# A change to a kernel

A Trainium2 kernel in Tile. Each change is traced through the code before it is run; then its result is given, and at the end why.

## The inputs

From the reference program:

~~~python
kernel_name = 'mk_sandwich_d1_jaxref_r2_b403cd'
_drawn_inputs = setup_inputs
def setup_inputs(seed: int=0):
    np.random.seed(seed)
    _w = jnp.asarray
    def _L0_attn_setup():
        import jax, jax.numpy as jnp
        import numpy as np
        H = 16
        W = 64
        NEG = -1000000000.0
        def _neighborhood(t, nb):
            tp = jnp.pad(t, ((0, 0), (W, W), (0, 0), (0, 0)))
            idx = jnp.arange(nb)[:, None] * W + jnp.arange(3 * W)[None, :]
            return tp[:, idx]
        key = jax.random.key(seed)
        k0, k1, k2 = jax.random.split(key, 3)
        B, N, C = (2, 2048, 512)
        x = jax.random.normal(k0, (B, N, C), dtype=jnp.float32)
        w_qkv = jax.random.normal(k1, (C, 3 * C), dtype=jnp.float32) * 0.02
        w_out = jax.random.normal(k2, (C, C), dtype=jnp.float32) * 0.02
        b_out = jnp.zeros((C,), dtype=jnp.float32)
        return {'x': x, 'w_qkv': w_qkv, 'w_out': w_out, 'b_out': b_out}
    _L0_attn_in = _L0_attn_setup()
    def _L0_ffn_setup():
        import jax, jax.numpy as jnp
        import numpy as np
        B, N, D = (4, 1024, 512)
        SPARSITY = 0.01
        key = jax.random.key(seed)
        k1, k2, k3 = jax.random.split(key, 3)
        x = jax.random.normal(k1, (B, N, D), dtype=jnp.float32)
        spatial = jax.random.normal(k2, (D, D), dtype=jnp.float32) * 0.02
        freq = jnp.fft.fft(spatial, axis=-1)
        k = int(D * SPARSITY)
        mag = jnp.abs(freq)
        kth = jax.lax.top_k(mag, k)[0][:, -1:]
        w_sparse = jnp.where(mag >= kth, freq, 0.0 + 0j)
        bias = jax.random.normal(k3, (D,), dtype=jnp.float32) * 0.01
        return {'x': x, 'w_freq_real': jnp.real(w_sparse).astype(jnp.float32), 'w_freq_imag': jnp.imag(w_sparse).astype(jnp.float32), 'bias': bias}
    _L0_ffn_in = _L0_ffn_setup()
    _d = {'L0_attn_x': _L0_attn_in['x'], 'L0_attn_w_qkv': _L0_attn_in['w_qkv'], 'L0_attn_w_out': _L0_attn_in['w_out'], 'L0_attn_b_out': _L0_attn_in['b_out'], 'L0_ffn_w_freq_real': _L0_ffn_in['w_freq_real'], 'L0_ffn_w_freq_imag': _L0_ffn_in['w_freq_imag'], 'L0_ffn_bias': _L0_ffn_in['bias']}
    _x0 = _d['L0_attn_x']
    _d['L0_attn_x'] = jax.random.normal(jax.random.fold_in(jax.random.key(seed), 1), (2, 8192, 512), dtype=_x0.dtype)
    del _x0
    return _d
def setup_inputs(seed=0):
    import zlib
    import numpy as np
    out = dict(_drawn_inputs(seed))
    spreads = {'L0_attn_b_out': (0.0, 0.1)}
    factors = {'L0_ffn_bias': 8.0}
    for name, (base, spread) in spreads.items():
        noise = np.random.default_rng([zlib.crc32(name.encode()), seed]).standard_normal(out[name].shape)
        drawn = base * np.exp(spread * noise) if base else spread * noise
        out[name] = jnp.asarray(drawn.astype(out[name].dtype))
    for name, factor in factors.items():
        out[name] = (out[name] * factor).astype(out[name].dtype)
    return out
~~~

## The kernel

This version passes the check below.

~~~python
import math
from collections import defaultdict
from contextlib import ExitStack
import numpy as np
import concourse.bass as bass
import concourse.tile as tile
from concourse import mybir
from concourse.masks import make_identity
from concourse._compat import with_exitstack
F32 = mybir.dt.float32
F32R = mybir.dt.float32r
AF = mybir.ActivationFunctionType
ALU = mybir.AluOpType
AX = mybir.AxisListType
P = 128
H = 16
W = 64
HALF = W // 2
EPS = 1e-5
MASKED = -1e30
LOWEST = -3e38
TB = 512
NB = TB // P
WIN = P + W
@with_exitstack
def kernel_body(
    ctx: ExitStack,
    tc: tile.TileContext,
    x: bass.AP,
    w_qkv: bass.AP,
    w_out: bass.AP,
    b_out: bass.AP,
    f_bias: bass.AP,
    xt: bass.AP,
    quads: bass.AP,
    edge_rows: bass.AP,
    edge_cols: bass.AP,
    dft: bass.AP,
    masks: bass.AP,
    fold: bass.AP,
    out: bass.AP,
):
    nc = tc.nc
    B, N, C = x.shape
    DH = C // H
    KC = C // P
    R = P // DH
    NCHUNK = N // TB
    NG = N // W
    SCALE = DH**-0.5
    K0 = NG
    BACK = P - HALF
    KW = NG + BACK + TB + HALF
    const = ctx.enter_context(tc.tile_pool(name="const", bufs=1))
    dram = ctx.enter_context(tc.tile_pool(name="dram", bufs=1, space=bass.MemoryType.DRAM))
    ident = const.tile([P, P], F32, name="ident")
    make_identity(nc, ident)
    identr = const.tile([P, P], F32R, name="identr")
    nc.vector.tensor_copy(identr, ident)
    neghalf = const.tile([P, NB], F32, name="neghalf")
    nc.gpsimd.memset(neghalf, -0.5)
    qkd = [[dram.tile([4, P, N], F32, name=f"qkd_{b}_{c}") for c in range(KC)] for b in range(B)]
    kgd = [dram.tile([KC, 2, P, NG], F32, name=f"kgd_{b}") for b in range(B)]
    vd = [dram.tile([N, C], F32, name=f"vd_{b}") for b in range(B)]
    attd = [dram.tile([KC, 2, P, N], F32, name=f"attd_{b}") for b in range(B)]
    wfd = dram.tile([C, C], F32, name="wfd")
    def passes(ps, pairs):
        terms = []
        for (wh, wl), (mh, ml) in pairs:
            terms += [(wh, mh), (wh, ml), (wl, mh)]
        for i, (w, m) in enumerate(terms):
            nc.tensor.matmul(ps, w, m, start=(i == 0), stop=(i == len(terms) - 1))
    def mean_rstd(pool, mv, n, name):
        r = pool.tile([P, NB], F32, tag="rstd", name=f"rstd_{name}", bufs=6)
        nc.gpsimd.tensor_scalar_add(r[:, :n], mv[:, :, 1], EPS)
        nc.gpsimd.tensor_tensor(r[:, :n], r[:, :n], neghalf[:, :n], ALU.pow)
        return r
    def stats(pool, mv, src, name):
        bs = pool.tile([P, 6], F32, tag="bs", name=f"bs_{name}", bufs=4)
        nc.vector.bn_stats(bs, src)
        nc.vector.bn_aggr(mv, bs)
    order = [(b, n) for b in range(B) for n in range(NCHUNK)]
    NK = len(order)
    units = [(b, n, c) for b, n in order for c in range(KC)]
    NU = len(units)
    ctx.enter_context(tc.manual_schedule())
    early = ctx.enter_context(ExitStack())
    early_ps = ctx.enter_context(ExitStack())
    ps_s = early_ps.enter_context(tc.tile_pool(name="ps_s", bufs=3, space=bass.MemoryType.PSUM))
    ks, qbufs, zd = [], [], []
    fixed, QS, MX = {}, {}, {}
    def inside(u):
        return 0 <= u < NU
    def heads(ap):
        return ap.rearrange("(r d) t -> d r t", d=DH)
    def key_query_tiles(pool, which):
        if "fold" not in fixed:
            fixed["fold"] = pool.tile([P, KW], F32, name="fold_f")
            nc.sync.dma_start(out=fixed["fold"][96:P, :], in_=fold)
        t = fixed["fold"]
        for c in which:
            k = pool.tile([P, R, KW], F32R, name=f"ks_{c}")
            q = pool.tile([P, R, TB], F32R, name=f"qs_{c}")
            nc.gpsimd.memset(q[96:P].bitcast(F32), 0.0)
            nc.vector.tensor_copy(k[96:P], t[96:P, :].unsqueeze(1).to_broadcast([P - 96, R, KW]))
            ks.append(k)
            qbufs.append(q)
    def early_tiles(kp):
        mask = fixed["mask"] = kp.tile([P, 3, WIN], F32, name="mask")
        nc.sync.dma_start(out=mask, in_=masks.rearrange("v q k -> q v k"))
        key_query_tiles(kp, (0, 1))
        zd.append(dram.tile([4, R, TB], F32, name="zd"))
        nc.sync.dma_start(out=zd[0], in_=qbufs[0][96 : 96 + 4].bitcast(F32))
    def load_unit(u, g):
        if not inside(u):
            return
        b, n, c = units[u]
        qs = QS[u] = qbufs[u % len(qbufs)]
        lo, hi = n * TB - BACK, (n + 1) * TB + HALF
        a, z = max(lo, 0), min(hi, N)
        if g == 0:
            nc.sync.dma_start(out=qs[96 : 96 + 4].bitcast(F32), in_=zd[0])
            if a > lo:
                nc.gpsimd.memset(ks[c][0:96, :, K0 : K0 + a - lo].bitcast(F32), 0.0)
            if z < hi:
                nc.gpsimd.memset(ks[c][0:96, :, K0 + z - lo : KW].bitcast(F32), 0.0)
        q, k = [(0, 2), (0, 3), (1, 2)][g]
        rows = slice(g * DH, (g + 1) * DH)
        nc.sync.dma_start(out=qs[rows].bitcast(F32), in_=heads(qkd[b][c][q, :, n * TB : (n + 1) * TB]))
        nc.sync.dma_start(
            out=ks[c][rows, :, K0 + a - lo : K0 + z - lo].bitcast(F32), in_=heads(qkd[b][c][k, :, a:z])
        )
        if n == 0:
            nc.sync.dma_start(out=ks[c][rows, :, 0:NG].bitcast(F32), in_=heads(kgd[b][c, k - 2]))
    def scores(u, i):
        b, n, c = units[u]
        j, r = divmod(i, R)
        if i == 0:
            MX[u] = fixed["wk"].tile([P, NB, 2, R], F32, tag="mx", name=f"mx_{u}", bufs=3)
        mx = MX[u]
        ps = ps_s.tile([P, NB, P], F32, tag="s", name=f"s_{u}_{i}").rearrange("p j q -> p (j q)")
        ps = ps[:, 0 : 2 * WIN].rearrange("p (i w) -> p i w", i=2)
        k = ks[c][:, r, :]
        both = bass.AP(tensor=k.tensor, offset=k.offset, ap=[k.ap[0], [K0 + W + j * P, 2], [1, WIN]])
        nc.tensor.matmul(ps, QS[u][:, r, j * P : (j + 1) * P], both, start=True, stop=True)
        nc.vector.tensor_reduce(mx[:, j, 0, r : r + 1], ps[:, 0, 0:NG], AX.X, ALU.max)
        variant = 0 if n == 0 and j == 0 else 2 if n == NCHUNK - 1 and j == NB - 1 else 1
        junk = fixed["wk"].tile([P, WIN], F32, tag="junk", name=f"junk_{u}_{i}")
        nc.vector.tensor_tensor_reduce(
            junk, ps[:, 1, :], fixed["mask"][:, variant, :], 1.0, LOWEST, ALU.add, ALU.max, mx[:, j, 1, r : r + 1]
        )
    def negate(u):
        mx = MX.pop(u)
        mm = fixed["wk"].tile([P, NB, 2, 2 * R], F32R, tag="mm", name=f"mm_{u}")
        flat = mx.rearrange("p j g r -> p j (g r)")
        nc.vector.tensor_scalar_mul(mm[:, :, 0], flat, -1.0)
        nc.vector.scalar_tensor_tensor(mm[:, :, 1], flat, -1.0, mm[:, :, 0], ALU.mult, ALU.subtract)
        MX[u] = mm
    def maxima(u):
        mm = MX.pop(u)
        pool, tag = (ps_s, "s") if u == 0 else (fixed["ps_n"], "n")
        pm = pool.tile([P, NB, P], F32, tag=tag, name=f"pm_{u}")[0 : 4 * R]
        for j in range(NB):
            nc.tensor.matmul(pm[:, j], mm[:, j].rearrange("p i k -> p (i k)"), identr, start=True, stop=True)
        mr = fixed["wk"].tile([4 * R, TB], F32R, tag="mr", name=f"mr_{u}", bufs=1)
        nc.scalar.copy(mr, pm.rearrange("k j q -> k (j q)"))
        MX[u] = mr
    def store_maxima(u):
        md = dram.tile([4 * R, TB], F32, tag="md", name=f"md_{u}", bufs=3)
        nc.sync.dma_start(out=md, in_=MX.pop(u).bitcast(F32))
        MX[u] = md
    def fold_maxima(u):
        nc.sync.dma_start(
            out=QS[u][96 : 96 + 4].bitcast(F32), in_=MX.pop(u).rearrange("(k r) t -> k r t", r=R)
        )
    with ExitStack() as cx:
        wp = cx.enter_context(tc.tile_pool(name="wp", bufs=1))
        ld = cx.enter_context(tc.tile_pool(name="ld", bufs=2))
        ps_t = cx.enter_context(tc.tile_pool(name="ps_t", bufs=1, space=bass.MemoryType.PSUM))
        ps_m = cx.enter_context(tc.tile_pool(name="ps_m", bufs=4, space=bass.MemoryType.PSUM))
        wh = wp.tile([P, KC, 3 * C], F32R, name="wh")
        wl = wp.tile([P, KC, 3 * C], F32R, name="wl")
        xs, raw, spread, xT, kgs = {}, {}, {}, {}, {}
        def load_x(k):
            if k < NK:
                b, n = order[k]
                xs[k] = ld.tile([P, NB, C], F32, tag="x", name=f"x_{k}", bufs=1)
                nc.sync.dma_start(
                    out=xs[k], in_=x[b, n * TB : (n + 1) * TB, :].rearrange("(j p) c -> p j c", p=P)
                )
        def load_xt(k):
            if k < NK:
                b, n = order[k]
                raw[k] = ld.tile([P, KC, TB], F32, tag="xt", name=f"xt_{k}")
                nc.sync.dma_start(
                    out=raw[k], in_=xt[b, :, n * TB : (n + 1) * TB].rearrange("(k p) t -> p k t", p=P)
                )
        def moments(k):
            st = {}
            def measure(j):
                if j == 0:
                    st["mv"] = ld.tile([P, NB, 2], F32, tag="mv", name=f"mv_{k}")
                stats(ld, st["mv"][:, j], xs[k][:, j], f"x{k}_{j}")
            def finish():
                load_x(k + 1)
                both = st["both"] = ld.tile([P, 2, NB], F32, tag="both", name=f"both_{k}")
                nc.gpsimd.tensor_copy(both[:, 0], st["mv"][:, :, 0])
                nc.gpsimd.tensor_scalar_add(both[:, 1], st["mv"][:, :, 1], EPS)
                nc.gpsimd.tensor_tensor(both[:, 1], both[:, 1], neghalf, ALU.pow)
            def turn():
                pt = ps_t.tile([P, P], F32, tag="t", name=f"pt_{k}")[0 : 2 * NB]
                nc.tensor.transpose(pt, st["both"].rearrange("p i j -> p (i j)"), ident)
                row = ld.tile([2 * NB, P], F32, tag="row", name=f"row_{k}")
                nc.scalar.copy(row, pt)
                rowd = st["rowd"] = dram.tile([2, TB], F32, tag="rowd", name=f"rowd_{k}", bufs=2)
                nc.sync.dma_start(out=rowd.rearrange("i (j t) -> (i j) t", t=P), in_=row)
            def fetch():
                spread[k] = ld.tile([P, 2, TB], F32, tag="spread", name=f"spread_{k}")
                nc.sync.dma_start(out=spread[k], in_=st["rowd"].partition_broadcast(P))
            return [lambda j=j: measure(j) for j in range(NB)] + [finish, turn, fetch]
        def normalize(k, kc):
            t, (mean, r) = raw[k][:, kc], (spread[k][:, i] for i in range(2))
            nc.vector.tensor_tensor(t, t, mean, ALU.subtract)
            nc.gpsimd.tensor_tensor(t, t, r, ALU.mult)
        def split_tokens(k, kc):
            if kc == 0:
                xT[k] = [ld.tile([P, KC, TB], F32R, tag=f"xT{i}", name=f"xT{i}_{k}") for i in range(2)]
            t = raw[k][:, kc]
            hi, lo = (a[:, kc] for a in xT[k])
            nc.scalar.copy(hi, t)
            nc.vector.tensor_tensor(lo, t, hi, ALU.subtract)
            if kc == KC - 1:
                load_xt(k + 2)
        second = moments(1)
        with tc.tile_pool(name="setup", bufs=1, side="right") as sp:
            HC = C // 2
            KH = HC // P
            def load(src, name):
                t = sp.tile(list(src.shape), F32, name=name)
                nc.sync.dma_start(out=t, in_=src)
                return t
            def halves(ap):
                return ap.rearrange("(t p) o -> p t o", p=P)
            def split(src, name):
                hi = sp.tile(list(src.shape), F32R, name=f"{name}_h")
                lo = sp.tile(list(src.shape), F32R, name=f"{name}_l")
                nc.scalar.copy(hi, src)
                nc.vector.tensor_tensor(lo, src, hi, ALU.subtract)
                return hi, lo
            def folded(which, ops):
                q = [load(halves(quads[which, i]), f"quad_{which}_{i}") for i in (0, 3, 1, 2)]
                first, s, d = ops
                nc.vector.tensor_tensor(q[0], q[0], q[1], first)
                nc.vector.tensor_tensor(q[2], q[2], q[3], first)
                nc.vector.tensor_tensor(q[1], q[s[0]], q[s[1]], s[2])
                nc.vector.tensor_tensor(q[3], q[d[0]], q[d[1]], d[2])
                return q[1], q[3]
            er = load(edge_rows.rearrange("(a i) o -> a i o", a=1), "er")
            ec = load(halves(edge_cols), "ec")
            a_cos, b_sin = folded(0, (ALU.add, (0, 2, ALU.add), (0, 2, ALU.subtract)))
            cos = load(halves(dft[0]), "dft_0")
            a_cos, cos = split(a_cos, "ac"), split(cos, "cos")
            a_sin, b_cos = folded(1, (ALU.subtract, (0, 2, ALU.add), (2, 0, ALU.subtract)))
            nc.vector.tensor_tensor(a_sin[0:1, 0], er[:, 0], er[:, 1], ALU.add)
            nc.vector.tensor_tensor(b_cos[:, :, 0], ec[:, :, 0], ec[:, :, 1], ALU.add)
            nc.vector.tensor_tensor(b_sin[:, :, 0], ec[:, :, 2], ec[:, :, 3], ALU.subtract)
            nc.vector.tensor_tensor(b_sin[0:1, 0], er[:, 3], er[:, 2], ALU.subtract)
            sin = load(halves(dft[1]), "dft_1")
            load_x(0)
            a_sin, sin, b_cos, b_sin = (
                split(t, name) for t, name in ((a_sin, "as"), (sin, "sin"), (b_cos, "bc"), (b_sin, "bs"))
            )
            def product(ps, terms, cols):
                passes(
                    ps,
                    [
                        ((a[0][:, k, cols], a[1][:, k, cols]), (f[0][:, k], f[1][:, k]))
                        for a, f in terms
                        for k in range(KH)
                    ],
                )
            pieces = {}
            def load_weights(i, c):
                cols = slice(i * C + c * P, i * C + (c + 1) * P)
                t = pieces[i, c] = sp.tile([P, KC, P], F32, tag="raw", name=f"w_{i}_{c}", bufs=4)
                nc.sync.dma_start(out=t, in_=w_qkv[:, cols].rearrange("(k p) o -> p k o", p=P))
            def split_weights(i, c):
                t = pieces[i, c]
                cols = slice(i * C + c * P, i * C + (c + 1) * P)
                nc.scalar.copy(wh[:, :, cols], t)
                nc.vector.tensor_tensor(wl[:, :, cols], t, wh[:, :, cols], ALU.subtract)
            parts = [(i, c) for c in range(KC) for i in range(2)] + [(2, c) for c in range(KC)]
            for i, p in enumerate(parts[:4]):
                load_weights(*p)
                if i == 1:
                    load_xt(0)
            def weights(i):
                split_weights(*parts[i])
                if i + 4 < len(parts):
                    load_weights(*parts[i + 4])
            first = moments(0)
            todo = [
                [lambda: weights(0), lambda: weights(1)],
                first[5:] + [lambda: load_xt(1)],
                [lambda: weights(2), lambda: weights(3)],
                [lambda: normalize(0, 0), lambda: normalize(0, 1), lambda: weights(4)],
                [lambda: split_tokens(0, 0), lambda: normalize(0, 2), lambda: split_tokens(0, 1), lambda: normalize(0, 3)],
                [lambda: split_tokens(0, 2), lambda: split_tokens(0, 3), lambda: weights(5), *second[:2]],
                [*second[2:5], lambda: weights(6), lambda: weights(7)],
                [lambda i=i: weights(i) for i in range(8, 12)],
            ]
            for step in first[:5]:
                step()
            sums = [sp.tile([P, KH, C], F32R, name=f"sum_{i}") for i in range(4)]
            for c in range(KH):
                cols = slice(c * P, (c + 1) * P)
                for i, terms in enumerate(([(a_cos, cos), (a_sin, sin)], [(b_cos, cos), (b_sin, sin)])):
                    pa = ps_m.tile([P, C], F32, tag="mm", name=f"pa_{c}_{i}")
                    product(pa, terms, cols)
                    hi, lo = sums[2 * i][:, c], sums[2 * i + 1][:, c]
                    nc.scalar.copy(hi, pa)
                    nc.vector.tensor_tensor(lo, pa, hi, ALU.subtract)
                    for step in todo.pop(0):
                        step()
            for d in range(KC):
                cols = slice(d * P, (d + 1) * P)
                pm = ps_m.tile([P, C], F32, tag="mm", name=f"pm_{d}")
                product(pm, [(sums[0:2], cos), (sums[2:4], sin)], cols)
                m = sp.tile([P, C], F32, tag="m", name=f"m_{d}", bufs=2)
                nc.scalar.mul(m, pm, 1.0 / C)
                nc.sync.dma_start(out=wfd[d * P : (d + 1) * P, :], in_=m)
                for step in todo.pop(0):
                    step()
        kpe = early.enter_context(tc.tile_pool(name="kpe", bufs=1, side="right"))
        fixed["wk"] = early.enter_context(tc.tile_pool(name="wke", bufs=2, side="right"))
        wk = cx.enter_context(tc.tile_pool(name="wk", bufs=2, side="right"))
        def project(k, c, st, is_k):
            b, n = order[k]
            hi, lo = xT[k]
            pp = ps_m.tile([P, TB], F32, tag="mm", name=f"pp_{k}_{c}_{is_k}")
            cols = slice(is_k * C + c * P, is_k * C + (c + 1) * P)
            passes(pp, [((wh[:, kc, cols], wl[:, kc, cols]), (hi[:, kc], lo[:, kc])) for kc in range(KC)])
            nc.scalar.copy(st[:, 2 * is_k], pp)
            nc.vector.tensor_tensor(st[:, 2 * is_k + 1], pp, st[:, 2 * is_k], ALU.subtract)
            if is_k:
                G = TB // W
                nc.gpsimd.tensor_copy(kgs[b][:, c, :, n * G : (n + 1) * G], st[:, 2:4, ::W])
                nc.sync.dma_start(
                    out=qkd[b][c][:, :, n * TB : (n + 1) * TB].rearrange("i p t -> p i t"),
                    in_=st.bitcast(F32),
                )
                if n == NCHUNK - 1:
                    nc.sync.dma_start(
                        out=kgd[b][c].rearrange("i p g -> p i g"), in_=kgs[b][:, c].bitcast(F32)
                    )
        def values(k, j):
            b, n = order[k]
            hi, lo = xT[k]
            toks = slice(j * P, (j + 1) * P)
            pv = ps_m.tile([P, C], F32, tag="mm", name=f"pv_{k}_{j}")
            passes(
                pv,
                [((hi[:, kc, toks], lo[:, kc, toks]), (wh[:, kc, 2 * C :], wl[:, kc, 2 * C :])) for kc in range(KC)],
            )
            v = wk.tile([P, C], F32, tag="v", name=f"v_{k}_{j}", bufs=4)
            if j % 2:
                nc.vector.tensor_copy(v, pv)
            else:
                nc.scalar.copy(v, pv)
            nc.sync.dma_start(out=vd[b][n * TB + j * P : n * TB + (j + 1) * P, :], in_=v)
        def beside(k):
            parts = [[] for _ in range(12)]
            if k == 0:
                for i in range(2):
                    parts[1 + i].append(second[5 + i])
            if k + 2 < NK:
                m = moments(k + 2)
                for i, at in enumerate((0, 0, 1, 1, 2, 4, 6)):
                    parts[at].append(m[i])
            if k + 1 < NK:
                for kc in range(KC):
                    parts[3 + 2 * kc].append(lambda kc=kc: normalize(k + 1, kc))
                    parts[5 + 2 * kc].append(lambda kc=kc: split_tokens(k + 1, kc))
            if k == NK - 2:
                parts[0].append(lambda: early_tiles(kpe))
                for u in range(2):
                    for g in range(3):
                        parts[5 + 3 * u + g].append(lambda u=u, g=g: load_unit(u, g))
            if k == NK - 1:
                steps = [lambda i=i: scores(0, i) for i in range(R * NB)] + [lambda: negate(0)]
                steps += [lambda i=i: scores(1, i) for i in range(3)] + [lambda: maxima(0), lambda: store_maxima(0)]
                steps += [lambda i=i: scores(1, i) for i in range(3, 11)] + [lambda: fold_maxima(0)]
                steps += [lambda i=i: scores(1, i) for i in range(11, R * NB)] + [lambda: negate(1)]
                for i, step in enumerate(steps):
                    parts[i * 12 // len(steps)].append(step)
            return parts
        for k, (b, n) in enumerate(order):
            if n == 0:
                kgs[b] = wk.tile([P, KC, 2, NG], F32R, tag="kgs", name=f"kgs_{b}")
            parts = beside(k)
            def aside():
                for step in parts.pop(0):
                    step()
            for c in range(KC):
                st = wk.tile([P, 4, TB], F32R, tag="qk", name=f"qk_{k}_{c}")
                for i in range(2):
                    aside()
                    project(k, c, st, i)
            for j in range(NB):
                aside()
                values(k, j)
    tail = ctx.enter_context(ExitStack())
    with ExitStack() as cx:
        keep = tail.enter_context(tc.tile_pool(name="keep", bufs=1))
        kp = cx.enter_context(tc.tile_pool(name="kp", bufs=1))
        wk = cx.enter_context(tc.tile_pool(name="wk2", bufs=4))
        wv = cx.enter_context(tc.tile_pool(name="wv", bufs=2))
        ps_p = cx.enter_context(tc.tile_pool(name="ps_p", bufs=2, space=bass.MemoryType.PSUM))
        ps_n = fixed["ps_n"] = cx.enter_context(tc.tile_pool(name="ps_n", bufs=2, space=bass.MemoryType.PSUM))
        ps_d = cx.enter_context(tc.tile_pool(name="ps_d", bufs=1, space=bass.MemoryType.PSUM))
        PT, VT, NUM, DEN, VG, RB = {}, {}, {}, {}, {}, {}
        key_query_tiles(kp, (2, 3))
        for g in range(3):
            load_unit(2, g)
        ones = keep.tile([P, 8, DH], F32, name="ones")
        nc.gpsimd.memset(ones, 0.0)
        for j in range(8):
            nc.gpsimd.memset(ones[:, j, j : j + 1], 1.0)
        def load_near(b, n):
            vh = wv.tile([P, C], F32, tag="vh", name=f"vh_{b}_{n}")
            if n == 0:
                nc.gpsimd.memset(vh[0:BACK], 0.0)
                nc.sync.dma_start(out=vh[BACK:P], in_=vd[b][0:HALF, :])
                VG[b] = wv.tile([NG, C], F32, tag="vg", name=f"vg_{b}")
                nc.sync.dma_start(out=VG[b], in_=vd[b].rearrange("(g w) c -> g w c", w=W)[:, 0, :])
            else:
                nc.sync.dma_start(out=vh, in_=vd[b][n * TB - BACK : n * TB + HALF, :])
            vt = wv.tile([P, NB, C], F32, tag="vt", name=f"vt_{b}_{n}")
            VT[b, n] = (vt, vh)
        def load_values(b, n, m):
            vt = VT[b, n][0]
            t0 = n * TB + HALF + m * P
            whole = min(2, (N - t0) // P)
            nc.sync.dma_start(
                out=vt[:, m : m + whole],
                in_=vd[b][t0 : t0 + whole * P, :].rearrange("(m p) c -> p m c", p=P),
            )
            if whole < 2:
                nc.gpsimd.memset(vt[P - HALF :, m + whole], 0.0)
                nc.sync.dma_start(out=vt[0 : P - HALF, m + whole], in_=vd[b][t0 + whole * P :, :])
        class Softmax:
            def __init__(self, u):
                self.u = u
                self.b, self.n, self.c = units[u]
                self.g, self.l = [None, None], [None, None]
                PT[u] = self
            def exp(self, dst, src):
                nc.scalar.activation(dst, src, AF.Exp, scale=SCALE)
            def product(self, ps, r, lo, m, q0, w):
                nc.tensor.matmul(
                    ps, ks[self.c][:, r, lo : lo + m], QS[self.u][:, r, q0 : q0 + w], start=True, stop=True
                )
            def local(self, ps, r, m, q0, w):
                self.product(ps, r, K0 + (m + 1) * P, P, q0, w)
            def glob(self, r):
                pair, i = divmod(r, 2)
                if i == 0:
                    self.g[pair] = wk.tile([NG, 2, TB], F32, tag="ptg", name=f"ptg_{self.u}_{pair}", bufs=4)
                ps = ps_p.tile([P, TB], F32, tag="p", name=f"pg_{self.u}_{r}")
                self.product(ps[0:NG], r, 0, NG, 0, TB)
                self.exp(self.g[pair][:, i], ps[0:NG])
            def first(self, r):
                pair, i = divmod(r, 2)
                if i == 0:
                    self.l[pair] = wk.tile([P, 2, 4 * WIN], F32, tag="ptl", name=f"ptl_{self.u}_{pair}", bufs=4)
                l = self.l[pair][:, i]
                ps = ps_p.tile([P, TB], F32, tag="p", name=f"pa_{self.u}_{r}")
                self.local(ps[:, 0:WIN], r, 0, 0, WIN)
                self.local(ps[:, WIN : 2 * WIN], r, 1, P, WIN)
                self.local(ps[:, 2 * WIN :], r, 3, 3 * P, P)
                self.exp(l[:, W : W + 2 * WIN], ps[:, 0 : 2 * WIN])
                self.exp(l[:, W + 3 * WIN :], ps[:, 2 * WIN :])
            def second(self, pair):
                pl = self.l[pair]
                ps = ps_p.tile([P, TB], F32, tag="p", name=f"pb_{self.u}_{pair}")
                for i in range(2):
                    self.local(ps[:, i * WIN : (i + 1) * WIN], 2 * pair + i, 2, 2 * P, WIN)
                for i in range(2):
                    self.local(ps[:, 2 * WIN + i * W : 2 * WIN + (i + 1) * W], 2 * pair + i, -1, 0, W)
                self.exp(
                    pl[:, :, W + 2 * WIN : W + 3 * WIN], ps[:, 0 : 2 * WIN].rearrange("p (i w) -> p i w", i=2)
                )
                self.exp(pl[:, :, 0:W], ps[:, 2 * WIN :].rearrange("p (i w) -> p i w", i=2))
            def select(self, pair):
                pl = self.l[pair].rearrange("p i w -> p (i w)")
                def part(at, w):
                    return bass.AP(tensor=pl.tensor, offset=pl.offset + at, ap=[pl.ap[0], [WIN, 8], [1, w]])
                def keep(at, w, step, base):
                    nc.gpsimd.affine_select(
                        part(at, w), part(at, w), [[0, 8], [step, w]], ALU.is_ge, 0.0, base=base, channel_multiplier=-step
                    )
                keep(W, P, 1, -1)
                keep(P, W, -1, 0)
                keep(0, W, -1, -W)
                if self.n == 0:
                    nc.gpsimd.memset(self.l[pair][0:BACK, :, 0:W], 0.0)
                if self.n == NCHUNK - 1:
                    nc.gpsimd.memset(self.l[pair][P - HALF :, :, W + 3 * WIN :], 0.0)
            def add(self, ps, fn, start):
                for r in range(R):
                    at, lhsT, rhs = fn(r)
                    dst = ps[r * DH : (r + 1) * DH, at]
                    if len(rhs.shape) == 3:
                        dst = dst.rearrange("p (m w) -> p m w", w=P)[:, :, 0 : rhs.shape[2]]
                    nc.tensor.matmul(dst, lhsT, rhs, start=start, stop=True, skip_group_check=True)
            def head(self, r):
                return slice((self.c * R + r) * DH, (self.c * R + r + 1) * DH)
            def num_g(self):
                NUM[self.u] = keep.tile([P, 2, TB], F32, tag="num", name=f"num_{self.u}", bufs=8)
                ps = ps_n.tile([P, TB], F32, tag="n", name=f"ng_{self.u}")
                vg = VG[self.b]
                self.add(ps, lambda r: (slice(0, TB), vg[:, self.head(r)], self.g[r // 2][:, r % 2]), True)
                nc.scalar.copy(NUM[self.u][:, 0], ps)
            def den_g(self):
                if self.c == 0:
                    DEN[self.b, self.n] = ps_d.tile([P, TB], F32, tag="d", name=f"den_{self.b}_{self.n}")
                self.add(
                    DEN[self.b, self.n],
                    lambda r: (slice(0, TB), ones[0:NG, 2 * self.c], self.g[r // 2][:, r % 2]),
                    self.c == 0,
                )
            def num_l(self, m):
                if m < 0:
                    self.nl = ps_n.tile([P, TB], F32, tag="n", name=f"nl_{self.u}")
                vt, vh = VT[self.b, self.n]
                v = vh if m < 0 else vt[:, m]
                at, src = max(m, 0) * P, W + m * WIN
                w = W if m < 0 else P if m == NB - 1 else WIN
                src = 0 if m < 0 else src
                self.add(
                    self.nl,
                    lambda r: (slice(at, at + w), v[:, self.head(r)], self.l[r // 2][:, r % 2, src : src + w]),
                    m < 0,
                )
                if m == NB - 1:
                    nc.scalar.copy(NUM[self.u][:, 1], self.nl)
            def den_l(self, late):
                first, w = (0, W) if late else (W, P)
                def of(r):
                    l = self.l[r // 2][:, r % 2]
                    return (
                        slice(0, TB),
                        ones[:, 2 * self.c + 1],
                        bass.AP(tensor=l.tensor, offset=l.offset + first, ap=[l.ap[0], [WIN, NB], [1, w]]),
                    )
                self.add(DEN[self.b, self.n], of, False)
        def den_copy(b, n):
            ds = keep.tile([P, TB], F32, tag="ds", name=f"ds_{b}_{n}", bufs=1)
            nc.scalar.copy(ds, DEN.pop((b, n)))
            RB[b, n] = ds
        def den_store(b, n):
            ds = RB[b, n]
            dd = RB[b, n] = dram.tile([R * 8, TB], F32, tag="dd", name=f"dd_{b}_{n}", bufs=2)
            for r in range(R):
                nc.sync.dma_start(out=dd[r * 8 : (r + 1) * 8, :], in_=ds[r * DH : r * DH + 8, :])
        def den_load(b, n):
            dd = RB[b, n]
            dc = RB[b, n] = keep.tile([P, R * 8 * TB // P], F32, tag="dc", name=f"dc_{b}_{n}", bufs=1)
            nc.sync.dma_start(out=dc, in_=dd.rearrange("k (a t) -> (k a) t", t=dc.shape[1]))
        def den_invert(b, n):
            dc = RB[b, n]
            rc = RB[b, n] = keep.tile(list(dc.shape), F32, tag="rc", name=f"rc_{b}_{n}", bufs=1)
            nc.vector.reciprocal(rc, dc)
        def rec_store(b, n):
            rc = RB[b, n]
            rd = dram.tile([R * 8, TB], F32, tag="rd", name=f"rd_{b}_{n}", bufs=2)
            nc.sync.dma_start(out=rd.rearrange("k (a t) -> (k a) t", t=rc.shape[1]), in_=rc)
            rb = keep.tile([P, 8, TB], F32, tag="rb", name=f"rb_{b}_{n}", bufs=1)
            RB[b, n] = (rd, rb)
        def rec_spread(b, n, r):
            rd, rb = RB[b, n]
            nc.sync.dma_start(
                out=rb[r * DH : (r + 1) * DH], in_=rd[r * 8 : (r + 1) * 8, :].partition_broadcast(DH)
            )
        def combine(u, g):
            b, n, c = units[u]
            num, rb = NUM[u], RB[b, n][1]
            eng = nc.vector if g else nc.gpsimd
            eng.tensor_tensor(num[:, g], num[:, g], rb[:, 2 * c + g], ALU.mult)
            if g == 1:
                nc.gpsimd.tensor_tensor(num[:, 1], num[:, 0], num[:, 1], ALU.add)
        def split(u, part):
            hi, lo = (NUM[u][:, i].bitcast(F32R) for i in range(2))
            if part == 0:
                nc.scalar.copy(hi, NUM[u][:, 1])
            else:
                nc.vector.tensor_tensor(lo, NUM[u][:, 1], hi, ALU.subtract)
        def store(u):
            b, n, c = units[u]
            nc.sync.dma_start(
                out=attd[b][c, :, :, n * TB : (n + 1) * TB].rearrange("i p t -> p i t"), in_=NUM.pop(u)
            )
        PLAN = """
            S S g0 ng
            S S mx a0 dg
            S S g1 a1 n- n0
            S S b0 n1
            S S g2 a2 n2
            S S g3 n3 dl
            S S a3 b1
            S S de
        """
        FIRST = """
            g0
            a0 g1
            mx a1 b0
            S S g2
            S S S S a2
            S S S S g3
            S S S S a3
            S S b1
        """
        FINAL = [(0, combine, 0), (1, combine, 1), (4, split, 0), (6, split, 1), (7, store)]
        FIRST_AT = 3
        plan, at_first = ([line.split() for line in p.strip().splitlines()] for p in (PLAN, FIRST))
        later = defaultdict(list)
        load_near(*units[0][0:2])
        for m in (0, 2):
            load_values(*units[0][0:2], m)
        for s in range(NU + 1):
            ops = {}
            if inside(s + 2):
                it = iter(range(R * NB))
                ops["S"] = lambda: scores(s + 2, next(it))
            if inside(s + 1):
                ops["mx"] = lambda: maxima(s + 1)
            if inside(s):
                e = Softmax(s)
                for r in range(R):
                    ops[f"g{r}"] = lambda r=r: e.glob(r)
                    ops[f"a{r}"] = lambda r=r: e.first(r)
                for pair in range(R // 2):
                    ops[f"b{pair}"] = lambda pair=pair: (e.second(pair), e.select(pair))
            if inside(s - 1):
                v = PT.pop(s - 1)
                ops |= {"ng": v.num_g, "dg": v.den_g, "n-": lambda: v.num_l(-1)}
                for m in range(NB):
                    ops[f"n{m}"] = lambda m=m: v.num_l(m)
                ops |= {"dl": lambda: v.den_l(True), "de": lambda: v.den_l(False)}
            also = later.pop(s, []) if s < NU - 1 else []
            also += [(g, lambda g=g: load_unit(s + 3, g)) for g in range(3)]
            if inside(s + 1):
                also += [(2, lambda: store_maxima(s + 1)), (4, lambda: fold_maxima(s + 1))]
                b, n, c = units[s + 1]
                if c == 0:
                    also.append((3, lambda b=b, n=n: load_near(b, n)))
                    also += [(5 + m, lambda b=b, n=n, m=m: load_values(b, n, m)) for m in (0, 2)]
            for i, line in enumerate(plan if s else at_first):
                for op in line:
                    if op in ops:
                        ops[op]()
                for at, fn, *_ in also:
                    if at == i:
                        fn()
            if inside(s + 2):
                negate(s + 2)
            if inside(s - 1) and units[s - 1][2] == KC - 1:
                b, n, c = units[s - 1]
                for slot, at, fn, *args in (
                    (1, 0, den_copy),
                    (1, 1, den_store),
                    (1, 4, den_load),
                    (1, 7, den_invert),
                    (2, 1, rec_store),
                    (2, 4, rec_spread, 0),
                    (2, 5, rec_spread, 1),
                    (2, 6, rec_spread, 2),
                    (2, 7, rec_spread, 3),
                ):
                    if s == NU and fn is den_copy:
                        den_copy(b, n)
                    else:
                        later[s + slot].append((at, lambda fn=fn, args=(b, n, *args): fn(*args)))
                for i in range(KC):
                    for at, fn, *args in FINAL:
                        slot, at = divmod(FIRST_AT * (i == 0) + at, len(plan))
                        u = s - KC + i
                        step = (at, lambda fn=fn, u=u, args=args: fn(u, *args), fn is combine and s < NU)
                        later[s + 3 + i + slot].append(step)
        rest = []
        for s in sorted(later):
            for _, fn, *now in sorted(later[s], key=lambda e: e[0]):
                if now == [True]:
                    fn()
                else:
                    rest.append(fn)
    early_ps.close()
    early.close()
    with ExitStack() as cx:
        kp = cx.enter_context(tc.tile_pool(name="kp3", bufs=1, side="right"))
        la = cx.enter_context(tc.tile_pool(name="la3", bufs=3))
        ld = cx.enter_context(tc.tile_pool(name="ld3", bufs=3))
        wk = cx.enter_context(tc.tile_pool(name="wk3", bufs=2))
        ps_o = cx.enter_context(tc.tile_pool(name="ps_o", bufs=3, space=bass.MemoryType.PSUM))
        ps_t = cx.enter_context(tc.tile_pool(name="ps_t3", bufs=2, space=bass.MemoryType.PSUM))
        ps_f = cx.enter_context(tc.tile_pool(name="ps_f", bufs=3, space=bass.MemoryType.PSUM))
        ah, xs = {}, {}
        def load_att(k):
            if k < NK:
                assert k < NK - 1 or not rest
                b, n = order[k]
                ah[k] = la.tile([P, KC, 2, TB], F32R, tag="att", name=f"att_{k}")
                nc.sync.dma_start(
                    out=ah[k].rearrange("p c i t -> p (c i) t").bitcast(F32),
                    in_=attd[b][:, :, :, n * TB : (n + 1) * TB].rearrange("c i p t -> p (c i) t"),
                )
        def load_x3(k):
            if k < len(order):
                b, n = order[k]
                xs[k] = ld.tile([P, NB, C], F32, tag="x", name=f"x3_{k}")
                nc.sync.dma_start(
                    out=xs[k], in_=x[b, n * TB : (n + 1) * TB, :].rearrange("(j p) c -> p j c", p=P)
                )
        def weights(src, name):
            t = kp.tile([P, KC, C], F32, name=f"{name}_f")
            nc.sync.dma_start(out=t, in_=src.rearrange("(k p) c -> p k c", p=P))
            hi = kp.tile([P, KC, C], F32R, name=f"{name}_h")
            lo = kp.tile([P, KC, C], F32R, name=f"{name}_l")
            def split():
                nc.scalar.copy(hi, t)
                nc.vector.tensor_tensor(lo, t, hi, ALU.subtract)
            return hi, lo, split
        wo = weights(w_out, "wo")
        load_att(0)
        wf = weights(wfd, "wf")
        bo = kp.tile([P, C], F32, name="bo")
        bf = kp.tile([P, C], F32, name="bf")
        nc.sync.dma_start(out=bo, in_=b_out.partition_broadcast(P))
        nc.sync.dma_start(out=bf, in_=f_bias.partition_broadcast(P))
        load_att(1)
        for k in range(3):
            load_x3(k)
        class Block:
            def __init__(self, k, j):
                self.k, self.j, self.name = k, j, f"{k}_{j}"
            def small(self, what, shape):
                return wk.tile([P, *shape], F32, tag=what[:2], name=f"{what}_{self.name}", bufs=8)
            def moments(self, src, which):
                mv = self.small(f"mv{which}", [1, 2])
                stats(wk, mv[:, 0, :], src, f"{which}{self.name}")
                return mv[:, 0, 0:1], mean_rstd(wk, mv, 1, f"{which}{self.name}")[:, 0:1]
            def shift(self, mean, r, which):
                sh = self.small(f"sh{which}", [1])
                nc.gpsimd.tensor_scalar(sh, mean, r, -1.0, ALU.mult, ALU.mult)
                return sh
            def project(self):
                att = ah[self.k]
                toks = slice(self.j * P, (self.j + 1) * P)
                self.po = ps_o.tile([P, C], F32, tag="o", name=f"po_{self.name}")
                passes(
                    self.po, [((att[:, c, 0, toks], att[:, c, 1, toks]), (wo[0][:, c], wo[1][:, c])) for c in range(KC)]
                )
            def aside(self):
                if self.j == 0:
                    load_att(self.k + 2)
                if self.k > 0 and rest:
                    rest.pop(0)()
            def first(self):
                self.t = wk.tile([P, C], F32, tag="t", name=f"t_{self.name}", bufs=3)
                nc.vector.tensor_tensor(self.t, self.po, bo, ALU.add)
                self.m1, self.r1 = self.moments(self.t, "a")
                self.s1 = self.shift(self.m1, self.r1, "a")
            def residual(self):
                self.x1 = xs[self.k][:, self.j, :]
                nc.vector.scalar_tensor_tensor(self.x1, self.t, self.r1, self.x1, ALU.mult, ALU.add)
                self.m2, self.r2 = self.moments(self.x1, "b")
                self.s2 = self.shift(self.m2, self.r2, "b")
            def normalize(self):
                self.xn = wk.tile([P, C], F32, tag="xn", name=f"xn3_{self.name}", bufs=3)
                nc.scalar.activation(self.xn, self.x1, AF.Identity, bias=self.s2, scale=self.r2)
            def transpose(self):
                pt = ps_t.tile([P, KC, P], F32, tag="t", name=f"pt3_{self.name}")
                for kc in range(KC):
                    nc.tensor.transpose(pt[:, kc, :], self.xn[:, kc * P : (kc + 1) * P], ident)
                hi = wk.tile([P, KC, P], F32R, tag="xh", name=f"xh_{self.name}")
                lo = wk.tile([P, KC, P], F32R, tag="xl", name=f"xl_{self.name}")
                nc.scalar.copy(hi, pt)
                nc.vector.tensor_tensor(lo, pt, hi, ALU.subtract)
                self.xT = (hi, lo)
            def ffn(self):
                hi, lo = self.xT
                self.pf = ps_f.tile([P, C], F32, tag="f", name=f"pf_{self.name}")
                passes(self.pf, [((hi[:, c], lo[:, c]), (wf[0][:, c], wf[1][:, c])) for c in range(KC)])
            def last(self):
                self.t2 = wk.tile([P, C], F32, tag="t2", name=f"t2_{self.name}", bufs=3)
                nc.vector.tensor_tensor(self.t2, self.pf, bf, ALU.add)
                m3, self.r3 = self.moments(self.t2, "c")
                s3 = self.shift(m3, self.r3, "c")
                self.s3 = self.small("sumc", [1])
                nc.gpsimd.tensor_tensor(self.s3, s3, self.s1, ALU.add)
            def finish(self):
                b, n = order[self.k]
                nc.scalar.activation(self.t2, self.t2, AF.Identity, bias=self.s3, scale=self.r3)
                nc.gpsimd.tensor_tensor(self.x1, self.x1, self.t2, ALU.add)
                if self.j == NB - 1:
                    nc.sync.dma_start(
                        out=out[b, n * TB : (n + 1) * TB, :].rearrange("(j p) c -> p j c", p=P),
                        in_=xs.pop(self.k),
                    )
                    load_x3(self.k + 3)
        blocks = [Block(k, j) for k in range(len(order)) for j in range(NB)]
        def of(i):
            return blocks[i] if 0 <= i < len(blocks) else None
        wo[2]()
        wf[2]()
        load_att(2)
        for i in range(len(blocks) + 6):
            for back, steps in (
                (3, ("transpose",)),
                (0, ("aside",)),
                (2, ("normalize",)),
                (5, ("finish",)),
                (0, ("project",)),
                (1, ("residual",)),
                (4, ("last",)),
                (3, ("ffn",)),
                (0, ("first",)),
            ):
                blk = of(i - back)
                for step in steps if blk else ():
                    getattr(blk, step)()
_INS = [
    "L0_attn_x",
    "L0_attn_w_qkv",
    "L0_attn_w_out",
    "L0_attn_b_out",
    "L0_ffn_bias",
]
def _folds(re, im):
    n = re.shape[0]
    h = n // 2
    to = slice(n - 1, h, -1)
    quads = np.zeros((2, 4, h, h), re.dtype)
    rows = np.zeros((4, h), re.dtype)
    cols = np.zeros((h, 4), re.dtype)
    for i, w in enumerate((re, im)):
        quads[i, 0] = w[:h, :h]
        quads[i, 1, :, 1:] = w[:h, to]
        quads[i, 2, 1:, :] = w[to, :h]
        quads[i, 3, 1:, 1:] = w[to, to]
        rows[2 * i] = w[h, :h]
        rows[2 * i + 1, 1:] = w[h, to]
        cols[:, 2 * i] = w[:h, h]
        cols[1:, 2 * i + 1] = w[to, h]
    rows[2, 0] = 0
    rows[3, 0] = re[h, h]
    return quads, rows, cols
def _dft(n):
    turn = np.outer(np.arange(n // 2 + 1), np.arange(n)) % n * (2.0 * math.pi / n)
    cos, sin = np.cos(turn), np.sin(turn)
    sin[0] = cos[-1]
    return np.stack([cos[:-1], sin[:-1]]).astype(np.float32)
def _masks():
    q = np.arange(P)[:, None]
    k = np.arange(WIN)[None, :]
    inside = (k >= q) & (k < q + W)
    seen = np.stack([inside & (k >= HALF), inside, inside & (k < P + HALF)])
    return np.where(seen, 0.0, MASKED).astype(np.float32)
def _fold(ng):
    f = np.zeros((P - 96, ng + P + TB), np.float32)
    f[0:4:2, :ng] = 1.0
    f[1:4:2, ng:] = 1.0
    return f
def kernel(**inputs):
    import concourse.bacc as bacc
    from concourse.bass_utils import run_bass_kernel_spmd
    nc = bacc.Bacc("TRN2", target_bir_lowering=False, num_devices=1)
    given = {name: np.ascontiguousarray(inputs[name]) for name in _INS}
    _, N, C = given["L0_attn_x"].shape
    given["xt"] = np.ascontiguousarray(given["L0_attn_x"].transpose(0, 2, 1))
    folds = _folds(np.asarray(inputs["L0_ffn_w_freq_real"]), np.asarray(inputs["L0_ffn_w_freq_imag"]))
    given |= dict(zip(("quads", "rows", "cols"), folds))
    given |= {"dft": _dft(C), "masks": _masks(), "fold": _fold(N // W)}
    arrays, args = {}, []
    for name, a in given.items():
        arrays[f"in_{name}_dram"] = a
        args.append(
            nc.dram_tensor(f"in_{name}_dram", a.shape, mybir.dt.from_np(a.dtype), kind="ExternalInput").ap()
        )
    shape = given["L0_attn_x"].shape
    args.append(nc.dram_tensor("out_0_dram", shape, F32, kind="ExternalOutput").ap())
    with tile.TileContext(nc) as tc:
        kernel_body(tc, *args)
    r = run_bass_kernel_spmd(nc, [arrays], core_ids=[0])
    return r.results[0]["out_0_dram"]
~~~

## The check

Each version is built for the chip and then run in the instruction-level simulator with its race detector on. The run must end, and the outputs must be finite and agree with the reference within bounds. A version can fail by a data race, a semaphore race, a deadlock, NaN or inf, wrong values, a read of memory that it has not written, or a refusal by the build. The simulator fills memory that was never written with NaN and refuses most reads of bytes that still belong to an earlier tile. Tile gives a tile its slot at its first write; tiles of one tag take their slots in the order in which the code first writes them, while other ready work may be reordered; a deadlock over slots is found when the kernel is built.

## Change 1, to the kernel above

~~~diff
--- before.py
+++ after.py
@@ -620,7 +620,7 @@
             S S S S a3
             S S b1
         """
-        FINAL = [(0, combine, 0), (1, combine, 1), (4, split, 0), (6, split, 1), (7, store)]
+        FINAL = [(0, combine, 0), (1, combine, 1), (7, split, 0), (9, split, 1), (10, store)]
         FIRST_AT = 3
         plan, at_first = ([line.split() for line in p.strip().splitlines()] for p in (PLAN, FIRST))
         later = defaultdict(list)
~~~

### Trace

1. One hunk, the list `FINAL`: `split` part 0 moves from offset 4 to 7, part 1 from 6 to 9, `store` from 7 to 10; `combine` stays at 0 and 1. Touched: the turn and line at which `NUM[u]` (tag "num", `bufs=8`, pool `keep`) gets its last accesses, the store into `attd`, and what ends up in `rest`.

2. Offsets to turns. `PLAN` has 8 lines, so `divmod(FIRST_AT * (i == 0) + at, len(plan))` divides by 8. For a group closing at turn s (units s-4..s-1), entries go to `later[s + 3 + i + slot]`.
 - i=0, old: split 7 and 9, store 10, so turn s+3 line 7, turn s+4 lines 1 and 2. New: 10, 12, 13, so turn s+4 lines 2, 4, 5.
 - i=1..3, old: lines 4, 6, 7 of turn s+3+i. New: split 0 on line 7 of turn s+3+i, split 1 on line 1 and store on line 2 of turn s+4+i.

3. Is the order within a unit kept? `combine` 0, `combine` 1, `split` 0, `split` 1, `store` stay in ascending order. `split` 0 overwrites `NUM[u][:, 0]` after the add in `combine(u, 1)` has read it, and `split` 1 reads `hi` after it is written. Data order holds; operands and engines are the same as before.

4. Does the later store collide with slot reuse of "num" in steady state? Unit u is first written by `nc.scalar.copy(NUM[self.u][:, 0], ps)` in `num_g`, on line 0 of turn u+1. Eight slots mean unit u+8 waits for the store of unit u. With u = s-4+i, unit u+8 is written in turn s+5+i.
 - First group, s=4: unit 0 stores in turn 8 line 5, unit 8 is written in turn 9. Unit 1: store turn 9, write turn 10. Unit 3: store turn 11, write turn 12.
 - Middle group, s=64: unit 63 stores in turn 71 line 2, unit 71 is written in turn 72.
 The margin is under one turn but positive while entries run in their turn.

5. Do they always run in their turn? B=2, NCHUNK=16, KC=4 give NU=128, and turns run 0..128. The line `also = later.pop(s, []) if s < NU - 1 else []` takes entries only through turn 126. Everything at 127 or beyond goes to the closing loop, where only entries with flag True (`fn is combine and s < NU`) run at once; the others are appended to `rest`.

6. The group closing at s=120 holds units 116..119. Unit 119 is i=3: combine in turn 126 lines 0 and 1, split 0 in turn 126 line 7. Old: split 1 and store also in turn 126, lines 6 and 7, hence executed. New: split 1 at turn 127 line 1 and store at turn 127 line 2, hence both land in `rest`. Unit 118 stores in turn 126 line 2, still executed.

7. Who needs the slot of unit 119? Unit 127 = 119+8. In turn 128 `inside(s - 1)` is true, and `ng` on line 0 emits the first write of `num_127`. Units 120..126 hold seven slots: the group closing at s=124 has its first store at turn 128 line 5, also deferred, and 124..127 finish later still. The eighth slot belongs to 119, whose split 1 and store have not been emitted.

8. Could the deferred work run ahead of that copy? `tc.manual_schedule()` is entered, and `rest` is drained only by `if self.k > 0 and rest: rest.pop(0)()`, after the blocks of k=0. On ScalarE, `num_127`'s copy precedes `wo[2]()`'s `nc.scalar.copy(hi, t)`. The Trainium skill's PSUM page makes the ScalarE and VectorE queues strict FIFO. On VectorE, `split(119, 1)` follows the `wo` subtraction, which reads that `hi`. So: copy 127 waits for the store of 119, which waits for split 1 of 119, which sits behind work waiting on ScalarE, which is stopped at copy 127. The cycle closes.

9. Remaining places: `rb` with `bufs=1` is read only by `combine`, whose timing did not move. The `assert k < NK - 1 or not rest` sees two more entries against over a hundred pops, so it holds.

10. Weighing: data order and steady-state slots are sound, but the tail asks for a ninth "num" tile before the store that frees one. This depends only on emission order and holds on every run. Forecast: a deadlock over the slots of "num", expected already when the kernel is built.

Verdict before the run: it deadlocks (chance of passing: 5 in 100).

### Result

The version deadlocked.

~~~text
DeadlockException: Deadlock detected!
Tile num_127_35561 (needed by I-35567, InstTensorCopy from kernel.py::523) is waiting for a slot of tag 'num' of pool 'keep' (bufs=8); all of that tag's slots are held by num_119_34059, num_120_34268, num_121_34489, num_122_34705, num_123_34920, num_124_35132, num_125_35336, num_126_35462.
Tile att_3_35837 (needed by I-35838, InstDMACopy from kernel.py::713) is waiting for a slot of tag 'att' of pool 'la3' (bufs=3); all of that tag's slots are held by att_0_35650, att_1_35660, att_2_35674.
If the tiles on a line above must be live at the same time, raise bufs= for their tag or give some of them another tag.
  line 892, in kernel: with tile.TileContext(nc) as tc:
~~~

## Trying a fix

Steps 6 to 8 found it: `num_127` waits while `num_119` to `num_126` fill the eight slots; `att_3`, held out by `att_0` to `att_2`, stalls behind it. The new offsets need turn 127, which the `NU - 1` cutoff excludes; admitting it emits 119's store before turn 128.

~~~diff
--- before.py
+++ after.py
@@ -648,5 +648,5 @@
                     ops[f"n{m}"] = lambda m=m: v.num_l(m)
                 ops |= {"dl": lambda: v.den_l(True), "de": lambda: v.den_l(False)}
-            also = later.pop(s, []) if s < NU - 1 else []
+            also = later.pop(s, []) if s < NU else []
             also += [(g, lambda g=g: load_unit(s + 3, g)) for g in range(3)]
             if inside(s + 1):
~~~

Turn 127 now emits split 1 and the store of unit 119 on lines 1 and 2, before `num_127` is written on line 0 of turn 128. It also takes both combines of unit 120, whose `rec_spread` calls ended in turn 126, as in steady state. No tile grows, and `rest` loses two entries. The remaining risk is an unforeseen wait where the tail meets the last phase; it looks small. Chance of passing: 92 in 100.

The patched version passed the check.

The run confirms that popping turn 127 in place clears the deadlock with all three later offsets kept; the patched version was not run on a chip. It cures the fault and adds no data dependency between instructions. It gives up only the deferral of turn 127's entries: both combines of unit 120 now come before turn 128 instead of after it. Turns from 128 on still go to the closing loop.

## Why change 1 failed

The deciding rule is in the message and the check: a tile takes its slot at its first write, and that write waits for a release. The release must therefore not depend, through the emission order, on the waiting write. Before the change, split 1 and the store of unit 119 lay in turn 126, lines 6 and 7, the last turn whose entries were popped.

On a chip. The build stops while the instructions are being ordered, so no program exists and nothing reaches a chip.

The trace in hindsight. Steps 6 and 7 decided it, and both hold: they name the turn that is not popped and the write that needs the slot. The pass of the patched version, which changes only that cutoff, bears them out.

Step 8 took `tc.manual_schedule()` to mean that each engine keeps the written order; its definition is not printed, and the result agrees. The step traced the loop through VectorE and the `wo` subtraction. It did not name the second waiter, `load_att(3)`, which is emitted before the first pop of `rest` and is held up by the same blocked `wo` copy. Step 9's two extra entries are right: 42 in `rest` against 40, with 112 pops before the assertion matters. The patched version is back at 40.

To carry over. When work is moved later in a software-pipelined loop, follow the last units past the final turn: check whether an entry crosses into a deferred list, and whether a pool slot it frees is needed by a write emitted before that list is drained.
